# A change to a kernel

A Trainium2 kernel in raw Bass. Each change is traced through the code before it is run; then its result is given, and at the end why.

## The inputs

The reference program's inputs, by name, type and shape:

~~~text
x: float32 [32, 64, 128]
ctx_1024: float32 [32, 64, 128]
fside_BxSx3_0: float32 [32, 64, 3]
L0_attn_gain: float32 []
L0_attn_w_q: float32 [128, 128]
L0_attn_w_k: float32 [128, 128]
L0_attn_w_v: float32 [128, 128]
L0_attn_w_o: float32 [128, 128]
L0_xattn_Wq: float32 [128, 128]
L0_xattn_bq: float32 [128]
L0_xattn_Wk: float32 [128, 128]
L0_xattn_bk: float32 [128]
L0_xattn_Wv: float32 [128, 128]
L0_xattn_bv: float32 [128]
L0_xattn_Wo: float32 [128, 128]
L0_xattn_bo: float32 [128]
L0_ffn_w_gate: int32 [384, 128]
L0_ffn_w_up: int32 [384, 128]
L0_ffn_w_down: int32 [128, 384]
L1_attn_w_q: float32 [128, 128]
L1_attn_s_q: float32 []
L1_attn_b_q: float32 [128]
L1_attn_w_k: float32 [128, 128]
L1_attn_s_k: float32 []
L1_attn_b_k: float32 [128]
L1_attn_w_v: float32 [128, 128]
L1_attn_s_v: float32 []
L1_attn_b_v: float32 [128]
L1_attn_w_o: float32 [128, 128]
L1_attn_s_o: float32 []
L1_attn_b_o: float32 [128]
L1_xattn_Wq: float32 [128, 128]
L1_xattn_bq: float32 [128]
L1_xattn_Wk: float32 [128, 128]
L1_xattn_bk: float32 [128]
L1_xattn_Wv: float32 [128, 128]
L1_xattn_bv: float32 [128]
L1_xattn_Wo: float32 [128, 128]
L1_xattn_bo: float32 [128]
L1_xattn_P: float32 [16, 16]
L1_ffn_w_gate: float32 [384, 128]
L1_ffn_w_up: float32 [384, 128]
L1_ffn_w_down: float32 [128, 384]
L2_attn_w_attn: float32 [128, 384]
L2_attn_w_proj: float32 [128, 128]
L2_xattn_ln_m_g: float32 [128]
L2_xattn_ln_m_b: float32 [128]
L2_xattn_ln_l_g: float32 [128]
L2_xattn_ln_l_b: float32 [128]
L2_xattn_Wq: float32 [128, 1024]
L2_xattn_Wkv: float32 [128, 2048]
L2_xattn_Wout: float32 [1024, 128]
L2_ffn_base_w: float32 [128, 128]
L2_ffn_base_b: float32 [128]
L2_ffn_lora_A: float32 [8, 128, 16]
L2_ffn_lora_B: float32 [8, 16, 128]
L2_ffn_router_w: float32 [8, 128]
L2_ffn_router_b: float32 [8]
L3_attn_Wq: float32 [128, 128]
L3_attn_Wk: float32 [128, 128]
L3_attn_Wv: float32 [128, 128]
L3_attn_conv_q: float32 [128, 4]
L3_attn_conv_k: float32 [128, 4]
L3_attn_conv_v: float32 [128, 4]
L3_attn_Wb: float32 [128, 4]
L3_attn_fir_s: float32 [128, 3]
L3_attn_fir_m: float32 [128, 15]
L3_attn_fir_l: float32 [128, 64]
L3_attn_gW1: float32 [2688, 256]
L3_attn_gb1: float32 [256]
L3_attn_gW2: float32 [256, 20]
L3_attn_gb2: float32 [20]
L3_attn_log_tau: float32 [4]
L3_attn_eps_logit: float32 [4, 5]
L3_attn_norm_w: float32 [32]
L3_attn_Wo: float32 [128, 128]
L3_xattn_Wq: float32 [128, 128]
L3_xattn_bq: float32 [128]
L3_xattn_Wk: float32 [128, 128]
L3_xattn_bk: float32 [128]
L3_xattn_Wv: float32 [128, 128]
L3_xattn_bv: float32 [128]
L3_xattn_Wo: float32 [128, 128]
L3_xattn_bo: float32 [128]
L3_ffn_router_w: float32 [128, 8]
L3_ffn_w1: float32 [8, 128, 128]
L3_ffn_w2: float32 [8, 128, 128]
L3_ffn_shared_gate_up: float32 [128, 256]
L3_ffn_shared_down: float32 [128, 128]
L3_ffn_shared_gate_w: float32 [128, 1]
~~~

## The kernel

This version passes the check below. Parts that the changes do not touch are left out, as marked.

~~~python
from contextlib import ExitStack
import numpy as np
import concourse.bass as bass
from concourse import mybir
ALU = mybir.AluOpType
ACT = mybir.ActivationFunctionType
AX = mybir.AxisListType.X
F32 = mybir.dt.float32
I32 = mybir.dt.int32
P = 128
SEQ = 64
B = 32
NTOK = B * SEQ
NT = NTOK // P
NS = 2
TS = 2
ST = TS * P
SQ = ST // SEQ
NITER = NT // (NS * TS)
H, HD = 16, 8
GR = 4
V9 = HD + 1
H2, D2 = 16, 64
KV2 = 2 * SEQ
HID = 384
NE = 8
RND = 1.5 * 2.0 ** 23
ARENA = 8704
PERIODS = np.geomspace(0.01, 1.0, 4).astype(np.float32)
INV_FREQ = (2.0 * np.pi / PERIODS).astype(np.float32)
PI_A, PI_B = 6.28125, 0.0019340515136718750
PI_C = float(2 * np.pi - PI_A - PI_B)
# ... lines 33 to 49 left out
    rows = np.arange(8)[:, None]
# ... lines 51 to 62 left out
def offsets(widths):
    at, n = {}, 0
    for name, w in widths:
        at[name] = (n, w)
        n += w
    return at, n
CONST_W = [(n, a.shape[1]) for n, a in constants().items()]
A_W = [("L0a_gain", 1)] + [(f"L0x_{n}", w) for n, w in (("Wq", P), ("Wk", P), ("Wv", P), ("Wo", P), ("bq", 1),
# ... lines 71 to 75 left out
RAW_W = [("L0a_w", 4 * P), ("L1f_w", 9 * P)]
C_W = [("L2a_w", 3 * P), ("L2a_Wo", P), ("L2x_mg", 1), ("L2x_mb", 1), ("L2x_lg", 1), ("L2x_lb", 1),
# ... lines 78 to 84 left out
NSTAT = 20 * 256
CONST, NCONST = offsets(CONST_W)
AW, NAW = offsets(A_W)
RAW, NRAW = offsets(RAW_W)
CW, NCW = offsets(C_W)
class Queue:
    def __init__(self, eng, sem):
        self.eng, self.sem, self.n, self.known = eng, sem, 0, {}
    def mark(self, ins):
        self.n += 1
        ins.then_inc(self.sem, 1)
        return self, self.n
    def wait(self, *tokens):
        for t in tokens:
            if t is None:
                continue
            q, n = t
            if self.known.get(q, 0) < n:
                self.eng.wait_ge(q.sem, n)
                self.known[q] = n
    def do(self, after, fn, *a, **k):
        self.wait(*after)
        return self.mark(fn(*a, **k))
    def reset(self):
        self.n, self.known = 0, {}
def bc(ap, axis, n):
    u = ap.unsqueeze(axis)
    shape = list(u.shape)
    shape[axis] = n
    return u.to_broadcast(shape)
def decoder(nc, x, ctx_in, coords, const_d, aw_d, raw_d, intw_d, cw_d, stat_d, out):
    es = ExitStack()
    with es:
        def sb(name, shape, dt=F32):
            return es.enter_context(nc.sbuf_tensor(name, shape, dt))
        X = sb("X", [P, NT, P])
        CT = sb("CT", [P, NTOK])
        CN = sb("CN", [P, NTOK])
        ROT = sb("ROT", [P, 2, NTOK])
        XT = ROT[:, 0, :]
        CC = sb("CC", [P, NCONST])
        WA = sb("WA", [P, NAW])
        WC = sb("WC", [P, NCW])
# ... lines 128 to 131 left out
        AR = sb("AR", [P, NS, ARENA])
        MASKS = sb("MASKS", [P, 24])
        SM = sb("SM", [P, 64])
        PR5 = sb("PR5", [P, 44])
        PS = [es.enter_context(nc.psum_tensor(f"PS{s}", [P, 4, 512], F32)) for s in range(NS)]
        sems = [es.enter_context(nc.semaphore(f"s_{n}")) for n in ("pe", "act", "dve", "pool")]
        s_load = es.enter_context(nc.semaphore("s_load"))
        s_late = es.enter_context(nc.semaphore("s_late"))
        s_raw = es.enter_context(nc.semaphore("s_raw"))
        s_out = es.enter_context(nc.semaphore("s_out"))
        pe, act, dve, pool = queues = [Queue(e, s) for e, s in zip((nc.tensor, nc.scalar, nc.vector, nc.gpsimd), sems)]
        V, A, G, T = nc.vector, nc.scalar, nc.gpsimd, nc.tensor
        def sync_all():
            nc.all_engine_barrier(sems_to_clear=range(sems[0].num, sems[-1].num + 1))
            for q in queues:
                q.reset()
        def drain_all():
            last = [(q, q.n) for q in queues if q.n]
            for q in queues:
                q.wait(*last)
            nc.sync.wait_ge(sems[2], dve.n)
            sync_all()
        def cc(name):
            o, w = CONST[name]
            return CC[:, o:o + w]
        def wa(name):
            o, w = AW[name]
            return WA[:, o:o + w]
        def wc(name):
            o, w = CW[name]
            return WC[:, o:o + w]
        ident = cc("ident")
# ... lines 164 to 200 left out
        for st in streams:
            pool.do([], G.memset, st.v2[:, :, :], 0.0)
            ones = pool.do([], G.memset, st.on[:, :, :], 0.0)
        for st in streams:
# ... lines 205 to 223 left out
        b = pool.do([b], G.tensor_tensor, rstd[:, :], rstd[:, :], bc(cc("half_neg")[:, 0], 1, NT), ALU.pow)
# ... lines 225 to 228 left out
        for k, (src, ready, dst) in enumerate([(ctok, None, CT)] * 4 + [(cnt, b2, CN)] * 4):
            s, t0 = k % 2, 4 * (k % 4)
            pe.wait(ready, ev[s])
            for j in range(4):
                m = T.transpose(PS[s][:, 0, j * P:(j + 1) * P], src[:, t0 + j, :], ident)
# ... lines 234 to 240 left out
        a = pool.do([a], G.tensor_tensor, SM[:, 8:12], SM[:, 4:8], bc(cc("half_pos")[:, 0], 1, 4), ALU.pow)
# ... lines 242 to 287 left out
        def mask_columns(o, w, name, scaled):
            for k, (bias, scale, mask) in enumerate((("bq", "sq", "parity"), ("bk", "sk", "pair"))):
                for h in range(2):
                    mk = cc(mask)[:, h:h + 1]
                    if scaled:
                        dve.do([], V.tensor_tensor, MASKS[:, o + 4 * k + 2 * h:o + 4 * k + 2 * h + 1], mk,
                               w(f"{name}_{scale}"), ALU.mult)
                    else:
                        dve.do([], V.tensor_copy, MASKS[:, o + 4 * k + 2 * h:o + 4 * k + 2 * h + 1], mk)
                    dve.do([], V.tensor_tensor, MASKS[:, o + 4 * k + 2 * h + 1:o + 4 * k + 2 * h + 2], mk,
                           w(f"{name}_{bias}"), ALU.mult)
        mask_columns(0, wa, "L0x", False)
        mask_columns(8, wa, "L1a", True)
        drain_all()
        def norm(st, ready):
            for j in range(TS):
                a = dve.do([ready], V.bn_stats, st.bn[:, j, :], st.x[:, j, :])
            dve.wait(a)
            for j in range(TS):
                a = dve.do([], V.bn_aggr, st.mv[:, j, :], st.bn[:, j, :])
            a = pool.do([a], G.tensor_scalar, st.sc[:, 0:TS], st.mv[:, :, 1], 1e-5, None, ALU.add)
            a = pool.do([a], G.tensor_tensor, st.sc[:, 2:2 + TS], st.sc[:, 0:TS], cc("half_neg")[:, 0:TS], ALU.pow)
            yield
            for j in range(TS):
                a = dve.do([a], V.tensor_scalar, st.xn[:, j, :], st.x[:, j, :], st.mv[:, j, 0:1],
                           st.sc[:, 2 + j:3 + j], ALU.subtract, ALU.mult)
            pe.wait(a)
            for j in range(TS):
                m = T.transpose(st.ps[:, 0, j * P:(j + 1) * P], st.xn[:, j, :], ident)
            m = pe.mark(m)
            yield
            st.normed = act.do([m], A.copy, st.xt[:, :], st.ps[:, 0, 0:ST])
            yield
        def values(st, src, ready, weight, bank):
            pe.wait(ready)
            w4 = weight.rearrange("p (r g n) -> p r g n", r=GR, g=2)
            for q in range(SQ):
                for g in range(2):
                    m = T.matmul(st.ps[64 * g:64 * g + 64, bank, q * SEQ:(q + 1) * SEQ],
                                 lhsT=src[:, q * SEQ:(q + 1) * SEQ], rhs=w4[:, :, g, :], start=True, stop=True)
            m = pe.mark(m)
            for g in range(2):
                rows = slice(64 * g, 64 * g + 64)
                src_v = st.ps[rows, bank, 0:SQ * SEQ].rearrange("p (n h d) -> p n h d", h=2, d=HD)
                dst_v = st.v2[rows, :, :].rearrange("p n (h g k) -> p n h g k", h=2, g=2)[:, :, :, g, 0:HD]
                t = act.do([m], A.copy, dst_v, src_v)
            return t
        def softmax(st, n, width, E, mx, scale):
            sc3 = st.ps[:, :, :].rearrange("p r (a k) -> p (r a) k", k=width)
            e3 = E.rearrange("p (n k) -> p n k", k=width)
            a = dve.do([n], V.tensor_reduce, mx, sc3, AX, ALU.max)
            s = dve.do([a], V.tensor_tensor, e3, sc3, bc(mx, 2, width), ALU.subtract)
            e = act.do([s], A.activation, E, E, ACT.Exp, scale=scale)
            return s, e
        def weigh(st, AT, ready, v_ready, eps):
            pe.wait(ready, v_ready)
            for q in range(SQ):
                for r in range(GR):
                    o = ((q % 2) * GR + r) * 4 * V9
                    m = T.matmul(st.ps[:, q // 2, o:o + 4 * V9], lhsT=AT[:, (r * SQ + q) * P:(r * SQ + q + 1) * P],
                                 rhs=st.v2[:, q * GR + r, :], start=True, stop=True)
            m = pe.mark(m)
            yield
            rec = st.sc[:, 256:320].rearrange("p (b n c) -> p b n c", b=2, c=4)
            for b in range(2):
                o5 = st.ps[:, b, 0:8 * 4 * V9].rearrange("p (n c k) -> p n c k", c=4, k=V9)
                if eps:
                    a = dve.do([m], V.tensor_scalar, rec[:, b, :, :], o5[:, :, :, HD], eps, None, ALU.add)
                    a = dve.do([a], V.reciprocal, rec[:, b, :, :], rec[:, b, :, :])
                else:
                    a = dve.do([m], V.reciprocal, rec[:, b, :, :], o5[:, :, :, HD])
            for b in range(2):
                for h in range(2):
                    rows = slice(64 * h, 64 * h + 64)
                    o5 = st.ps[rows, b, 0:8 * 4 * V9].rearrange("p (n h g k) -> p n h g k", h=2, g=2, k=V9)
                    dst = st.on[rows, :, :].rearrange("p q (r g h d) -> p (q r) g h d", r=GR, g=2, h=2)
                    r4 = rec[rows, b, :, :].rearrange("p n (h g) -> p n h g", h=2)[:, :, h, :]
                    a = dve.do([a], V.tensor_tensor, dst[:, 8 * b:8 * b + 8, :, h, :], o5[:, :, h, :, 0:HD],
                               bc(r4, 3, HD), ALU.mult)
            st.weighed = a
            yield
        def project_out(st, weight, scale_v, bias_v, scale_o, res):
            pe.wait(st.weighed)
            for q in range(SQ):
                m = T.matmul(st.ps[:, 2, q * SEQ:(q + 1) * SEQ], lhsT=st.on[:, q, :], rhs=cc("fold"),
                             start=True, stop=True)
            m = pe.mark(m)
            if bias_v is None:
                a = act.do([m], A.copy, st.ot[:, :], st.ps[:, 2, 0:ST])
            else:
                a = act.do([m], A.activation, st.ot[:, :], st.ps[:, 2, 0:ST], ACT.Identity, scale=scale_v,
                           bias=bias_v)
            yield
            pe.wait(a)
            for j in range(TS):
                m = T.matmul(st.ps[:, 3, j * P:(j + 1) * P], lhsT=st.ot[:, j * P:(j + 1) * P], rhs=weight,
                             start=True, stop=True)
            m = pe.mark(m)
            y = st.ps[:, 3, 0:ST].rearrange("p (j d) -> p j d", d=P)
            st.done = dve.do([m, res[1]], V.scalar_tensor_tensor, st.x[:, :, :], y, scale_o, res[0],
                             ALU.mult, ALU.add)
            yield
        def attention(st, name, w, src, masks=None, mix=None, rope=None, scale_v=1.0, scale_o=1.0):
# ... lines 391 to 399 left out
            m = pe.mark(m)
            v_ready = values(st, src, st.normed, w(f"{name}_Wv"), 1)
            yield
            E, AT = ar[:, 4096:6144], ar[:, 6144:8192]
            mx = st.sc[:, 64:96]
            if mix is None:
                qm = ar[:, 0:2 * ST].rearrange("p (q h t) -> p q h t", q=SQ, h=2)
                km = ar[:, 2 * ST:4 * ST].rearrange("p (q h t) -> p q h t", q=SQ, h=2)
                if rope:
                    cs, r = rope
                    rq = ar[:, 4 * ST:8 * ST].rearrange("p (c n t) -> p c n t", c=2, n=2)
                    for c, biases in enumerate((("bq", "bk"), ("bqp", "bkp"))):
                        for k, bias in enumerate(biases):
                            a = dve.do([m, r], V.scalar_tensor_tensor, rq[:, c, k, :], ps[:, 2 * k, c * ST:(c + 1) * ST],
                                       w(f"{name}_{bias}"), cs[:, c, :], ALU.add, ALU.mult)
                    a = dve.do([a], V.tensor_tensor, rq[:, 0, :, :], rq[:, 0, :, :], rq[:, 1, :, :], ALU.add)
                    evs = []
                    for k, dst in enumerate((qm, km)):
                        for h in range(2):
                            mk = cc(("parity", "pair")[k])[:, h:h + 1]
                            src3 = rq[:, 0, k, :].rearrange("p (q t) -> p q t", q=SQ)
                            if h == 0:
                                evs.append(dve.do([a], V.tensor_scalar, dst[:, :, h, :], src3, mk, None, ALU.mult))
                            else:
                                evs.append(pool.do([a], G.tensor_scalar, dst[:, :, h, :], src3, mk, None, ALU.mult))
                else:
                    evs = []
                    for k, dst in enumerate((qm, km)):
                        for h in range(2):
                            o = masks + 4 * k + 2 * h
                            src3 = ps[:, 2 * k, 0:ST].rearrange("p (q t) -> p q t", q=SQ)
                            if k == 0:
                                evs.append(dve.do([m], V.tensor_scalar, dst[:, :, h, :], src3, MASKS[:, o:o + 1],
                                                  MASKS[:, o + 1:o + 2], ALU.mult, ALU.add))
                            else:
                                evs.append(act.do([m], A.activation, dst[:, :, h, :], src3, ACT.Identity,
                                                  scale=MASKS[:, o:o + 1], bias=MASKS[:, o + 1:o + 2]))
                yield
                pe.wait(v_ready, *evs)
                for q in range(SQ):
                    for r in range(GR):
                        rows = slice(32 * r, 32 * r + 32)
                        m = T.matmul(ps[:, r, q * P:(q + 1) * P], lhsT=qm[rows, q, :, :], rhs=km[rows, q, :, :],
                                     start=True, stop=True)
                m = pe.mark(m)
            else:
                qf, kf = E[:, 0:ST], E[:, ST:2 * ST]
                a = dve.do([m], V.tensor_scalar, qf, ps[:, 0, 0:ST], w(f"{name}_bq"), None, ALU.add)
                b = act.do([m], A.activation, kf, ps[:, 2, 0:ST], ACT.Identity, bias=w(f"{name}_bk"))
                qp = ar[:, 0:16 * ST].rearrange("p (q g t) -> p q g t", q=SQ, g=H)
                q3 = qf.rearrange("p (q t) -> p q t", q=SQ)
                ts = [None] * 3
                for g in range(H):
                    if g % 8 < 3:
                        ts[0] = pool.do([a], G.tensor_scalar, qp[:, :, g, :], q3, mix[:, g:g + 1], None, ALU.mult)
                    elif g % 8 < 6:
                        ts[1] = dve.do([a], V.tensor_scalar, qp[:, :, g, :], q3, mix[:, g:g + 1], None, ALU.mult)
                    else:
                        ts[2] = act.do([a], A.activation, qp[:, :, g, :], q3, ACT.Copy, scale=mix[:, g:g + 1])
                yield
                pe.wait(v_ready, b, *ts)
                for q in range(SQ):
                    for g in range(H // 2):
                        o = q * P + (g % 2) * SEQ
                        m = T.matmul(ps[:, g // 2, o:o + SEQ], lhsT=qp[:, q, 2 * g:2 * g + 2, :],
                                     rhs=kf[:, q * SEQ:(q + 1) * SEQ], start=True, stop=True)
                m = pe.mark(m)
            yield
            s, e = softmax(st, m, SEQ, E, mx, float(1 / np.sqrt(np.float32(HD))))
            yield
            pe.wait(s, e)
            for n in range(SQ * GR):
                m = T.transpose(ps[:, n // 4, (n % 4) * P:(n % 4 + 1) * P], E[:, n * P:(n + 1) * P], ident)
            m = pe.mark(m)
            yield
            p2 = ps[:, :, :].rearrange("p r n -> p (r n)")
            c1 = act.do([m], A.copy, AT[:, 0:1024], p2[:, 0:1024])
            c2 = dve.do([m], V.tensor_copy, AT[:, 1024:2048], p2[:, 1024:2048])
            yield
            pe.wait(c1)
            yield from weigh(st, AT, c2, v_ready, None)
            yield from project_out(st, w(f"{name}_Wo"), scale_v, w(f"{name}_bv"), scale_o, (st.xb[:, :, :], xb))
        def l0_attention(st):
            yield from norm(st, st.done)
            ps, ar = st.ps, st.ar
            pe.wait(st.normed)
# ... lines 486 to 491 left out
            qk = ar[:, 0:512].rearrange("p (j n d) -> p j n d", j=TS, d=HD)
            sq = ar[:, 512:1024].rearrange("p (j n d) -> p j n d", j=TS, d=HD)
            vt = ar[:, 1024:1024 + ST]
            pq = ps[:, 0:TS, 0:2 * P].rearrange("p j (n d) -> p j n d", d=HD)
            a = act.do([m], A.square, sq, pq)
            vt_ready = act.do([m], A.copy, vt, ps[:, 2, 0:ST])
            ss = st.sc[:, 64:128].rearrange("p (j n) -> p j n", j=TS)
            a = dve.do([a], V.tensor_reduce, ss, sq, AX, ALU.add)
            a = pool.do([a], G.tensor_scalar, ss, ss, 1.0 / HD, None, ALU.mult)
            a = pool.do([a], G.tensor_tensor, ss, ss, bc(bc(cc("half_pos")[:, 0], 1, 2 * H), 1, TS), ALU.pow)
            yield
            a = dve.do([a], V.tensor_scalar, ss, ss, 1e-4, None, ALU.add)
            a = dve.do([a], V.reciprocal, ss, ss)
            a = dve.do([a], V.tensor_tensor, qk, pq, bc(ss, 3, HD), ALU.mult)
            qf = ar[:, 0:512].rearrange("p (j n) -> p j n", j=TS)
            pe.wait(a)
            for q in range(SQ):
                rows = slice(SEQ * (q % 2), SEQ * (q % 2) + SEQ)
                m = T.matmul(ps[:, q % 2, (q // 2) * P:(q // 2 + 1) * P], lhsT=qf[rows, q // 2, 0:P],
                             rhs=qf[rows, q // 2, P:2 * P], start=True, stop=True)
            m = pe.mark(m)
# ... lines 513 to 568 left out
        def l2_attention(st):
# ... lines 570 to 581 left out
            a = dve.do([m], V.tensor_scalar, lo, qk, 0.0, None, ALU.min)
            a = act.do([a], A.activation, lo, lo, ACT.Exp)
            a = dve.do([a], V.scalar_tensor_tensor, f, qk, 0.0, lo, ALU.max, ALU.add)
            dst = ar[:, 1024:2048].rearrange("p (k q h t) -> p k q h t", k=2, q=SQ, h=2)
            evs = []
            for k in range(2):
                for h in range(2):
                    eng, on = ((dve, V), (pool, G))[k]
                    mk = cc(("parity", "pair")[k])[:, h:h + 1]
                    evs.append(eng.do([a], on.tensor_scalar, dst[:, k, :, h, :],
                                      f[:, k * ST:(k + 1) * ST].rearrange("p (q t) -> p q t", q=SQ), mk, None, ALU.mult))
            yield
            pe.wait(v_ready, *evs)
            for q in range(SQ):
                for r in range(GR):
                    rows = slice(32 * r, 32 * r + 32)
                    m = T.matmul(ps[:, r, q * P:(q + 1) * P], lhsT=dst[rows, 1, q, :, :], rhs=dst[rows, 0, q, :, :],
                                 start=True, stop=True)
            m = pe.mark(m)
            AT = ar[:, 6144:8192]
            a = dve.do([m], V.tensor_tensor, AT.rearrange("p (n k) -> p n k", k=P),
                       ps[:, :, :].rearrange("p r (q k) -> p (r q) k", k=P), bc(cc("causal"), 1, GR * SQ), ALU.mult)
            yield
            yield from weigh(st, AT, a, v_ready, 1e-6)
            yield from project_out(st, wc("L2a_Wo"), 1.0, None, 1.0, (st.x[:, :, :], st.done))
        def l2_cross(st):
            yield from norm(st, st.done)
            ps, ar = st.ps, st.ar
            for j in range(TS):
# ... lines 611 to 615 left out
            a = pool.do([a], G.tensor_tensor, st.sc[:, 2:2 + TS], st.sc[:, 0:TS], cc("half_neg")[:, 0:TS], ALU.pow)
# ... lines 617 to 619 left out
            E = ar[:, 6400:8448]
            AT = ar[:, 2048:4096]
# ... lines 622 to 636 left out
            for half in range(TS):
# ... lines 638 to 640 left out
                for c in range(8):
                    m = T.matmul(ps[:, c // 4, (c % 4) * P:(c % 4 + 1) * P], lhsT=wc("L2x_Wq")[:, c * P:(c + 1) * P],
                                 rhs=kvt[:, :, SEQ:KV2], start=True, stop=True)
                m = pe.mark(m)
                for h in range(2):
                    rows = slice(64 * h, 64 * h + 64)
                    src = ps[rows, 0:2, :].rearrange("p b (n t) -> p (b n) t", t=SEQ)
                    dst = qB[rows, :, :, :, :].rearrange("p c q h t -> p (c q) h t")[:, :, h, :]
                    q_ready = dve.do([m, z1], V.tensor_copy, dst, src)
                yield
                for q in range(2):
                    b0 = 2 - 2 * q
                    pe.wait(q_ready)
                    for n in range(2):
                        m = T.matmul(ps[:, b0 + n, :], lhsT=kvt[:, q, :],
                                     rhs=wc("L2x_Wkv")[:, 1024 + 512 * n:1536 + 512 * n], start=True, stop=True)
                    m = pe.mark(m)
                    src = ps[:, b0:b0 + 2, :].rearrange("p b (n d) -> p (b n) d", d=D2)
                    dst = vB[:, q, :].rearrange("p (h k) -> p h k", k=D2 + 1)[:, :, 0:D2]
                    v_ready = act.do([m, z2], A.copy, dst, src)
                    yield
                pe.wait(v_ready)
                for c in range(8):
                    m = T.matmul(ps[:, c // 2, (c % 2) * 256:(c % 2) * 256 + 256], lhsT=wc("L2x_Wkv")[:, c * P:(c + 1) * P],
                                 rhs=kvt, start=True, stop=True)
                m = pe.mark(m)
                p2 = ps[:, :, :].rearrange("p b n -> p (b n)")
                kf = ar[:, 2048:4096]
                k1 = act.do([m], A.copy, kf[:, 0:1024], p2[:, 0:1024])
                k2 = dve.do([m], V.tensor_copy, kf[:, 1024:2048], p2[:, 1024:2048])
                yield
                pe.wait(k1, k2)
                for q in range(2):
                    for c in range(8):
                        m = T.matmul(ps[:, 2 * q + c // 4, (c % 4) * P:(c % 4 + 1) * P], lhsT=qB[:, c, q, :, :],
                                     rhs=kB[:, c, q * KV2:(q + 1) * KV2], start=True, stop=True)
                m = pe.mark(m)
                yield
                s, e = softmax(st, m, KV2, E, st.sc[:, 64:80], D2 ** -0.5)
                yield
                pe.wait(s, e)
                for n in range(16):
                    m = T.transpose(ps[:, n // 4, (n % 4) * P:(n % 4 + 1) * P], E[:, n * P:(n + 1) * P], ident)
                m = pe.mark(m)
                c1 = act.do([m], A.copy, AT[:, 0:1024], p2[:, 0:1024])
                c2 = dve.do([m], V.tensor_copy, AT[:, 1024:2048], p2[:, 1024:2048])
                yield
                pe.wait(c1, c2)
                for q in range(2):
                    for h in range(H2):
                        o = (q * 8 + h // 2) * P + (h % 2) * 64
                        b, n = h // 7, (h % 7) * (D2 + 1)
                        m = T.matmul(ps[64 * q:64 * q + 64, b, n:n + D2 + 1], lhsT=AT[:, o:o + 64],
                                     rhs=vB[:, q, h * (D2 + 1):(h + 1) * (D2 + 1)], start=True, stop=True)
                m = pe.mark(m)
                yield
                O, OT = E[:, 0:1024], E[:, 1024:2048]
# ... lines 698 to 720 left out
                yield
        def ranks(st, lg, ready, ties, gt, cnt):
            le = bc(lg, 3, NE)
            lj = bc(lg, 2, NE)
            a = dve.do([ready], V.tensor_tensor, gt, lj, le, ALU.is_gt)
            if ties is not None:
                b = dve.do([ready], V.tensor_tensor, ties, lj, le, ALU.is_equal)
                b = dve.do([b], V.tensor_tensor, ties, ties,
                           bc(cc("before").rearrange("p (e j) -> p e j", e=NE), 1, TS), ALU.mult)
                a = dve.do([a, b], V.tensor_tensor, gt, gt, ties, ALU.add)
            return dve.do([a], V.tensor_reduce, cnt, gt, AX, ALU.add)
        def l2_ffn(st):
# ... lines 733 to 736 left out
            N = P + NE
# ... lines 738 to 854 left out
        def l3_attention(st):
# ... lines 856 to 904 left out
            for k in range(2):
                for j in range(TS):
                    m = T.matmul(ps[:, 2, 16 + (k * TS + j) * 4:16 + (k * TS + j) * 4 + 4],
                                 lhsT=sq[:, k * ST + j * P:k * ST + (j + 1) * P], rhs=cc("headsel"), start=True, stop=True)
            m = pe.mark(m)
            ss = sc[:, 16:32].rearrange("p (k h j) -> p k h j", k=2, j=TS)
            r = dve.do([m], V.tensor_scalar, ss.rearrange("p k h j -> p k j h"),
                       ps[:, 2, 16:32].rearrange("p (k j h) -> p k j h", k=2, h=4), 1e-6, None, ALU.add)
            rr = sc[:, 32:48].rearrange("p (k h j) -> p k h j", k=2, j=TS)
            r2 = pool.do([r], G.tensor_tensor, sc[:, 32:48], sc[:, 16:32], bc(cc("half_neg")[:, 0], 1, 16), ALU.pow)
            dd = sc[:, 48:56].rearrange("p (h j) -> p h j", j=TS)
            br = sc[:, 56:64].rearrange("p (h j) -> p h j", j=TS)
            d = dve.do([r], V.reciprocal, dd, ss[:, 1, :, :])
            d = dve.do([d, b], V.tensor_tensor, dd, dd, beta, ALU.mult)
            b2 = dve.do([r2, b], V.tensor_tensor, br, rr[:, 1, :, :], beta, ALU.mult)
            first = True
            for n, (K, o) in enumerate(((3, 0), (15, 3), (64, 18))):
                f4 = fir[:, n * ST:(n + 1) * ST].rearrange("p (q t) -> p q t", q=SQ)
                for tap in range(K):
                    src = vp[:, :, 64 - K + tap:128 - K + tap]
                    wt = wc("L3a_fir")[:, o + tap:o + tap + 1]
                    if tap == 0:
                        fa = dve.do([f], V.tensor_scalar, f4, src, wt, None, ALU.mult)
                    else:
                        fa = dve.do([fa], V.scalar_tensor_tensor, f4, src, wt, f4, ALU.mult, ALU.add)
                yield
            pe.wait(fa)
            for j in range(TS):
                for n in range(4):
                    src = (fir[:, n * ST + j * P:n * ST + (j + 1) * P] if n < 3 else v_t[:, j * P:(j + 1) * P])
                    m = T.transpose(ps[:, j, n * P:(n + 1) * P], src, ident)
            m = pe.mark(m)
            for j in range(TS):
# ... lines 938 to 948 left out
            yv, zv, wv = (ar[:, D0 + 4864 + 256 * n:D0 + 5120 + 256 * n].rearrange("p (n k) -> p n k", k=32)
                          for n in range(3))
            pe.wait(p1, p2)
            for j in range(TS):
                for h in range(4):
# ... lines 954 to 1033 left out
            stt = sc[:, 320:480].rearrange("p (n s) -> p n s", s=4)
            raw3 = sc[:, 480:600].rearrange("p (s n) -> p s n", s=3)
            s_ = act.do([a], A.square, pr, ar[:, 1536:2816])
            b = dve.do([a], V.tensor_reduce, raw3[:, 0, :], p4, AX, ALU.add)
            c = dve.do([a], V.tensor_reduce, raw3[:, 2, :], p4, AX, ALU.add, apply_absolute_value=True)
            e = dve.do([s_], V.tensor_reduce, raw3[:, 1, :], pr.rearrange("p (n d) -> p n d", d=32), AX, ALU.add)
            for k, src in enumerate((b, e, c)):
                a = dve.do([src], V.tensor_scalar, stt[:, :, k], raw3[:, k, :], 1.0 / 32, None, ALU.mult)
            c = pool.do([e, a], G.tensor_tensor, stt[:, :, 3], raw3[:, 1, :], bc(cc("half_pos")[:, 0], 1, 40), ALU.pow)
            yield
            pe.wait(c, a)
            for j in range(TS):
                m = T.transpose(ps[0:80, 0, j * P:(j + 1) * P], sc[:, 320 + 80 * j:400 + 80 * j], ident)
            m = pe.mark(m)
            sT = ar[0:80, D0 + 1280:D0 + 1280 + ST]
            a = act.do([m], A.copy, sT, ps[0:80, 0, 0:ST])
            pe.wait(a)
            for c in range(2):
# ... lines 1052 to 1085 left out
            for j in range(TS):
                prj = pr[:, 640 * j:640 * j + 640]
                pw = lg[:, j, :].rearrange("p (h c) -> p c h", c=5)
                b = dve.do([a], V.tensor_tensor, prj.rearrange("p (c h d) -> p c h d", c=5, h=4),
                           paths[:, j, :, :].rearrange("p c (h d) -> p c h d", h=4), bc(pw, 3, 32), ALU.mult)
                b = dve.do([b], V.tensor_reduce, o_[:, j * P:(j + 1) * P], prj.rearrange("p (c n) -> p n c", c=5), AX, ALU.add)
            yield
            oh = o_.rearrange("p (n d) -> p n d", d=32)
            sq2 = ar[:, D0 + 2304:D0 + 2560]
            a = act.do([b], A.square, sq2, o_)
            a = dve.do([a], V.tensor_reduce, mx, sq2.rearrange("p (n d) -> p n d", d=32), AX, ALU.add)
            a = dve.do([a], V.tensor_scalar, mx, mx, 1.0 / 32, 1e-5, ALU.mult, ALU.add)
            a = pool.do([a], G.tensor_tensor, mx, mx, bc(cc("half_neg")[:, 0], 1, 8), ALU.pow)
            a = dve.do([a], V.tensor_tensor, oh, oh, bc(mx, 2, 32), ALU.mult)
            a = dve.do([a], V.tensor_tensor, oh, oh, bc(wc("L3a_nw"), 1, 8), ALU.mult)
            pe.wait(a)
            for j in range(TS):
                m = T.transpose(ps[:, 3, j * P:(j + 1) * P], o_[:, j * P:(j + 1) * P], ident)
            m = pe.mark(m)
            a = act.do([m], A.copy, st.ot[:, :], ps[:, 3, 0:ST])
            yield
            pe.wait(a)
# ... lines 1108 to 1114 left out
        def alternate(gens, lag):
            live = [[k * lag, g] for k, g in enumerate(gens)]
            while live:
                for item in list(live):
                    if item[0] > 0:
                        item[0] -= 1
                    elif next(item[1], "end") == "end":
                        live.remove(item)
# ... lines 1123 to 1143 left out
        U = flat[:, 0:6144].rearrange("p (k n) -> p k n", k=3)
        Gt = flat[:, 6144:12288].rearrange("p (k n) -> p k n", k=3)
        XQ = [flat[:, 12288 + 512 * n:12800 + 512 * n] for n in range(2)]
        TH = [flat[:, 13312 + 1536 * n:14848 + 1536 * n].rearrange("p (k n) -> p k n", k=3) for n in range(2)]
        NC = 4
        CH = NTOK // NC
        AM = sb("AM", [P, 16])
        SCB = sb("SCB", [P, 16])
        row = sb("row", [1, P])
        top = sb("top", [1, 1])
        bank = [PS[n // 4][:, n % 4, :] for n in range(8)]
        def global_scale(col, ready, dst, factor=None):
            pe.wait(ready)
            m = pe.mark(T.transpose(bank[7][0:1, 0:P], col, ident))
            a = dve.do([m], V.tensor_reduce, top[:, :], bank[7][0:1, 0:P], AX, ALU.max)
# ... lines 1159 to 1168 left out
        def chunk(t, c):
            return t[:, :, c * CH:(c + 1) * CH]
# ... lines 1171 to 1175 left out
        u_w, g_w = [None] * NC, [None] * NC
        for c in range(NC):
# ... lines 1178 to 1193 left out
            a = dve.do([g_w[c]], V.tensor_reduce, AM[:, 5 + c:6 + c], chunk(Gt, c), mybir.AxisListType.XY, ALU.max,
                       apply_absolute_value=True)
        a = dve.do([a], V.tensor_reduce, AM[:, 9:11], AM[:, 1:9].rearrange("p (a b) -> p a b", a=2), AX, ALU.max)
        pe.wait(*evac)
        su = global_scale(AM[:, 9:10], a, 2)
        sg = global_scale(AM[:, 10:11], su, 4)
        for c in range(NC):
            u, g, th_ = chunk(U, c), chunk(Gt, c), TH[c % 2]
            a = act.do([sg], A.activation, u, u, ACT.Identity, scale=SCB[:, 3:4], bias=cc("round"))
            u_w[c] = pool.do([a], G.tensor_scalar, u, u, RND, None, ALU.subtract)
            a = dve.do([sg], V.tensor_scalar, g, g, SCB[:, 5:6], RND, ALU.mult, ALU.add)
            a = dve.do([a], V.tensor_scalar, g, g, RND, SCB[:, 4:5], ALU.subtract, ALU.mult)
            a = act.do([a, g_w[c - 2] if c >= 2 else None], A.activation, th_, g, ACT.Tanh, scale=0.5)
            a = dve.do([a], V.tensor_scalar, th_, th_, 32768.0, 32768.0 + RND, ALU.mult, ALU.add)
            a = dve.do([a], V.tensor_scalar, th_, th_, RND, 65535.0, ALU.subtract, ALU.min)
            g_w[c] = dve.do([a], V.scalar_tensor_tensor, g, th_, 1.0 / 65536, g, ALU.mult, ALU.mult)
            a = dve.do([g_w[c]], V.tensor_reduce, AM[:, 1 + c:2 + c], g, mybir.AxisListType.XY, ALU.max,
                       apply_absolute_value=True)
        a = dve.do([a], V.tensor_reduce, AM[:, 9:10], AM[:, 1:5], AX, ALU.max)
# ... lines 1213 to 1294 left out
def kernel(**inputs):
# ... lines 1296 to 1299 left out
    def rows(vec):
        return np.broadcast_to(np.reshape(vec, (1, -1)), (P, np.size(vec)))
    def col(vec):
        return np.reshape(vec, (P, 1))
    def chunks(a):
        return a.reshape(-1, P, a.shape[1]).transpose(1, 0, 2).reshape(P, -1)
    def pack(table, widths):
        parts = [table[n] for n, _ in widths]
        for p_, (n, w) in zip(parts, widths):
            assert p_.shape == (P, w), (n, p_.shape, w)
        return np.ascontiguousarray(np.concatenate(parts, axis=1))
# ... lines 1311 to 1358 left out
    aps = [nc.dram_tensor(n, a.shape, mybir.dt.from_np(a.dtype), kind="ExternalInput").ap() for n, a in arrays.items()]
    out = nc.dram_tensor("out_0", (NTOK, P), F32, kind="ExternalOutput").ap()
# ... lines 1361 to 1364 left out
~~~

## The check

Each version is built for the chip and then run in the instruction-level simulator with its race detector on. The run must end, and the outputs must be finite and agree with the reference within bounds. A version can fail by a data race, a semaphore race, a deadlock, NaN or inf, wrong values, a read of memory that it has not written, or a refusal by the build. The simulator fills memory that was never written with NaN and refuses most reads of bytes that still belong to an earlier tile.

## Change 1, to the kernel above

~~~diff
--- before.py
+++ after.py
@@ -332,17 +332,43 @@
                 dst_v = st.v2[rows, :, :].rearrange("p n (h g k) -> p n h g k", h=2, g=2)[:, :, :, g, 0:HD]
                 t = act.do([m], A.copy, dst_v, src_v)
             return t
-        def softmax(st, n, width, E, mx, scale):
-            sc3 = st.ps[:, :, :].rearrange("p r (a k) -> p (r a) k", k=width)
-            e3 = E.rearrange("p (n k) -> p n k", k=width)
-            a = dve.do([n], V.tensor_reduce, mx, sc3, AX, ALU.max)
-            s = dve.do([a], V.tensor_tensor, e3, sc3, bc(mx, 2, width), ALU.subtract)
-            e = act.do([s], A.activation, E, E, ACT.Exp, scale=scale)
-            return s, e
+        def softmax(st, scored, width, E, AT, scale):
+            ps, exps, copies = st.ps, [], []
+            for r in range(GR):
+                n = 512 // width
+                sc3 = ps[:, r, :].rearrange("p (a k) -> p a k", k=width)
+                er = E[:, 512 * r:512 * r + 512]
+                mx = st.sc[:, 64 + 8 * r:64 + 8 * r + n]
+                a = dve.do([scored[r]], V.tensor_reduce, mx, sc3, AX, ALU.max)
+                a = dve.do([a], V.tensor_tensor, er.rearrange("p (a k) -> p a k", k=width), sc3, bc(mx, 2, width),
+                           ALU.subtract)
+                exps.append(act.do([a], A.activation, er, er, ACT.Exp, scale=scale))
+                if r % 2:
+                    yield
+            for r in range(GR):
+                pe.wait(exps[r])
+                for n in range(4):
+                    m = T.transpose(ps[:, r, n * P:(n + 1) * P], E[:, (4 * r + n) * P:(4 * r + n + 1) * P], ident)
+                m = pe.mark(m)
+                on, fn = ((act, A.copy), (dve, V.tensor_copy))[r % 2]
+                copies.append(on.do([m], fn, AT[:, 512 * r:512 * r + 512], ps[:, r, :]))
+                if r % 2:
+                    yield
+            return copies
+        def rsqrt(y, x_, tmp, ready):
+            yi, xi = y.bitcast(I32), x_.bitcast(I32)
+            a = dve.do([ready], V.tensor_scalar, yi, xi, 1, None, ALU.logical_shift_right)
+            a = dve.do([a], V.tensor_scalar, yi, yi, -1, 0x5f3759df, ALU.mult, ALU.add)
+            for _ in range(3):
+                a = dve.do([a], V.tensor_tensor, tmp, y, x_, ALU.mult)
+                a = dve.do([a], V.scalar_tensor_tensor, tmp, tmp, -0.5, y, ALU.mult, ALU.mult)
+                a = dve.do([a], V.scalar_tensor_tensor, y, tmp, 1.5, y, ALU.add, ALU.mult)
+            return a
         def weigh(st, AT, ready, v_ready, eps):
-            pe.wait(ready, v_ready)
-            for q in range(SQ):
-                for r in range(GR):
+            pe.wait(v_ready, ready[0], ready[1])
+            for r in range(GR):
+                pe.wait(ready[r])
+                for q in range(SQ):
                     o = ((q % 2) * GR + r) * 4 * V9
                     m = T.matmul(st.ps[:, q // 2, o:o + 4 * V9], lhsT=AT[:, (r * SQ + q) * P:(r * SQ + q + 1) * P],
                                  rhs=st.v2[:, q * GR + r, :], start=True, stop=True)
@@ -401,7 +427,6 @@
             v_ready = values(st, src, st.normed, w(f"{name}_Wv"), 1)
             yield
             E, AT = ar[:, 4096:6144], ar[:, 6144:8192]
-            mx = st.sc[:, 64:96]
             if mix is None:
                 qm = ar[:, 0:2 * ST].rearrange("p (q h t) -> p q h t", q=SQ, h=2)
                 km = ar[:, 2 * ST:4 * ST].rearrange("p (q h t) -> p q h t", q=SQ, h=2)
@@ -421,7 +446,7 @@
                             if h == 0:
                                 evs.append(dve.do([a], V.tensor_scalar, dst[:, :, h, :], src3, mk, None, ALU.mult))
                             else:
-                                evs.append(pool.do([a], G.tensor_scalar, dst[:, :, h, :], src3, mk, None, ALU.mult))
+                                evs.append(act.do([a], A.activation, dst[:, :, h, :], src3, ACT.Copy, scale=mk))
                 else:
                     evs = []
                     for k, dst in enumerate((qm, km)):
@@ -436,48 +461,40 @@
                                                   scale=MASKS[:, o:o + 1], bias=MASKS[:, o + 1:o + 2]))
                 yield
                 pe.wait(v_ready, *evs)
-                for q in range(SQ):
-                    for r in range(GR):
-                        rows = slice(32 * r, 32 * r + 32)
-                        m = T.matmul(ps[:, r, q * P:(q + 1) * P], lhsT=qm[rows, q, :, :], rhs=km[rows, q, :, :],
-                                     start=True, stop=True)
-                m = pe.mark(m)
+                scored = []
+                for r0 in (0, 2):
+                    for q in range(SQ):
+                        for r in (r0, r0 + 1):
+                            rows = slice(32 * r, 32 * r + 32)
+                            m = T.matmul(ps[:, r, q * P:(q + 1) * P], lhsT=qm[rows, q, :, :], rhs=km[rows, q, :, :],
+                                         start=True, stop=True)
+                    scored += [pe.mark(m)] * 2
             else:
-                qf, kf = E[:, 0:ST], E[:, ST:2 * ST]
+                qf, kf = AT[:, 0:ST], AT[:, ST:2 * ST]
                 a = dve.do([m], V.tensor_scalar, qf, ps[:, 0, 0:ST], w(f"{name}_bq"), None, ALU.add)
                 b = act.do([m], A.activation, kf, ps[:, 2, 0:ST], ACT.Identity, bias=w(f"{name}_bk"))
                 qp = ar[:, 0:16 * ST].rearrange("p (q g t) -> p q g t", q=SQ, g=H)
                 q3 = qf.rearrange("p (q t) -> p q t", q=SQ)
-                ts = [None] * 3
+                ts = []
                 for g in range(H):
-                    if g % 8 < 3:
-                        ts[0] = pool.do([a], G.tensor_scalar, qp[:, :, g, :], q3, mix[:, g:g + 1], None, ALU.mult)
-                    elif g % 8 < 6:
-                        ts[1] = dve.do([a], V.tensor_scalar, qp[:, :, g, :], q3, mix[:, g:g + 1], None, ALU.mult)
+                    if g % 8 < 5:
+                        ts.append(dve.do([a], V.tensor_scalar, qp[:, :, g, :], q3, mix[:, g:g + 1], None, ALU.mult))
                     else:
-                        ts[2] = act.do([a], A.activation, qp[:, :, g, :], q3, ACT.Copy, scale=mix[:, g:g + 1])
-                yield
-                pe.wait(v_ready, b, *ts)
-                for q in range(SQ):
-                    for g in range(H // 2):
-                        o = q * P + (g % 2) * SEQ
-                        m = T.matmul(ps[:, g // 2, o:o + SEQ], lhsT=qp[:, q, 2 * g:2 * g + 2, :],
-                                     rhs=kf[:, q * SEQ:(q + 1) * SEQ], start=True, stop=True)
-                m = pe.mark(m)
-            yield
-            s, e = softmax(st, m, SEQ, E, mx, float(1 / np.sqrt(np.float32(HD))))
-            yield
-            pe.wait(s, e)
-            for n in range(SQ * GR):
-                m = T.transpose(ps[:, n // 4, (n % 4) * P:(n % 4 + 1) * P], E[:, n * P:(n + 1) * P], ident)
-            m = pe.mark(m)
-            yield
-            p2 = ps[:, :, :].rearrange("p r n -> p (r n)")
-            c1 = act.do([m], A.copy, AT[:, 0:1024], p2[:, 0:1024])
-            c2 = dve.do([m], V.tensor_copy, AT[:, 1024:2048], p2[:, 1024:2048])
-            yield
-            pe.wait(c1)
-            yield from weigh(st, AT, c2, v_ready, None)
+                        ts.append(act.do([a], A.activation, qp[:, :, g, :], q3, ACT.Copy, scale=mix[:, g:g + 1]))
+                yield
+                pe.wait(v_ready, b)
+                scored = []
+                for r in range(GR):
+                    pe.wait(*ts[4 * r:4 * r + 4])
+                    for q in range(SQ):
+                        for g in (2 * r, 2 * r + 1):
+                            o = q * P + (g % 2) * SEQ
+                            m = T.matmul(ps[:, r, o:o + SEQ], lhsT=qp[:, q, 2 * g:2 * g + 2, :],
+                                         rhs=kf[:, q * SEQ:(q + 1) * SEQ], start=True, stop=True)
+                    scored.append(pe.mark(m))
+            yield
+            copies = yield from softmax(st, scored, SEQ, E, AT, float(1 / np.sqrt(np.float32(HD))))
+            yield from weigh(st, AT, copies, v_ready, None)
             yield from project_out(st, w(f"{name}_Wo"), scale_v, w(f"{name}_bv"), scale_o, (st.xb[:, :, :], xb))
         def l0_attention(st):
             yield from norm(st, st.done)
@@ -497,10 +514,10 @@
             vt_ready = act.do([m], A.copy, vt, ps[:, 2, 0:ST])
             ss = st.sc[:, 64:128].rearrange("p (j n) -> p j n", j=TS)
             a = dve.do([a], V.tensor_reduce, ss, sq, AX, ALU.add)
-            a = pool.do([a], G.tensor_scalar, ss, ss, 1.0 / HD, None, ALU.mult)
-            a = pool.do([a], G.tensor_tensor, ss, ss, bc(bc(cc("half_pos")[:, 0], 1, 2 * H), 1, TS), ALU.pow)
-            yield
-            a = dve.do([a], V.tensor_scalar, ss, ss, 1e-4, None, ALU.add)
+            yield
+            a = rsqrt(st.sc[:, 256:320], st.sc[:, 64:128], st.sc[:, 320:384], a)
+            a = dve.do([a], V.tensor_tensor, st.sc[:, 64:128], st.sc[:, 64:128], st.sc[:, 256:320], ALU.mult)
+            a = dve.do([a], V.tensor_scalar, ss, ss, float(1 / np.sqrt(HD)), 1e-4, ALU.mult, ALU.add)
             a = dve.do([a], V.reciprocal, ss, ss)
             a = dve.do([a], V.tensor_tensor, qk, pq, bc(ss, 3, HD), ALU.mult)
             qf = ar[:, 0:512].rearrange("p (j n) -> p j n", j=TS)
@@ -586,23 +603,28 @@
             evs = []
             for k in range(2):
                 for h in range(2):
-                    eng, on = ((dve, V), (pool, G))[k]
                     mk = cc(("parity", "pair")[k])[:, h:h + 1]
-                    evs.append(eng.do([a], on.tensor_scalar, dst[:, k, :, h, :],
-                                      f[:, k * ST:(k + 1) * ST].rearrange("p (q t) -> p q t", q=SQ), mk, None, ALU.mult))
+                    src3 = f[:, k * ST:(k + 1) * ST].rearrange("p (q t) -> p q t", q=SQ)
+                    if k == 0:
+                        evs.append(dve.do([a], V.tensor_scalar, dst[:, k, :, h, :], src3, mk, None, ALU.mult))
+                    else:
+                        evs.append(act.do([a], A.activation, dst[:, k, :, h, :], src3, ACT.Copy, scale=mk))
             yield
             pe.wait(v_ready, *evs)
-            for q in range(SQ):
-                for r in range(GR):
-                    rows = slice(32 * r, 32 * r + 32)
-                    m = T.matmul(ps[:, r, q * P:(q + 1) * P], lhsT=dst[rows, 1, q, :, :], rhs=dst[rows, 0, q, :, :],
-                                 start=True, stop=True)
-            m = pe.mark(m)
             AT = ar[:, 6144:8192]
-            a = dve.do([m], V.tensor_tensor, AT.rearrange("p (n k) -> p n k", k=P),
-                       ps[:, :, :].rearrange("p r (q k) -> p (r q) k", k=P), bc(cc("causal"), 1, GR * SQ), ALU.mult)
-            yield
-            yield from weigh(st, AT, a, v_ready, 1e-6)
+            masked = []
+            for r0 in (0, 2):
+                for q in range(SQ):
+                    for r in (r0, r0 + 1):
+                        rows = slice(32 * r, 32 * r + 32)
+                        m = T.matmul(ps[:, r, q * P:(q + 1) * P], lhsT=dst[rows, 1, q, :, :], rhs=dst[rows, 0, q, :, :],
+                                     start=True, stop=True)
+                m = pe.mark(m)
+                for r in (r0, r0 + 1):
+                    masked.append(dve.do([m], V.tensor_tensor, AT[:, 512 * r:512 * r + 512].rearrange("p (n k) -> p n k", k=P),
+                                         ps[:, r, :].rearrange("p (q k) -> p q k", k=P), bc(cc("causal"), 1, SQ), ALU.mult))
+            yield
+            yield from weigh(st, AT, masked, v_ready, 1e-6)
             yield from project_out(st, wc("L2a_Wo"), 1.0, None, 1.0, (st.x[:, :, :], st.done))
         def l2_cross(st):
             yield from norm(st, st.done)
@@ -647,10 +669,13 @@
                     src = ps[rows, 0:2, :].rearrange("p b (n t) -> p (b n) t", t=SEQ)
                     dst = qB[rows, :, :, :, :].rearrange("p c q h t -> p (c q) h t")[:, :, h, :]
                     q_ready = dve.do([m, z1], V.tensor_copy, dst, src)
-                yield
+                p2 = ps[:, :, :].rearrange("p b n -> p (b n)")
+                kf = ar[:, 2048:4096]
+                prev = None
                 for q in range(2):
                     b0 = 2 - 2 * q
-                    pe.wait(q_ready)
+                    if q:
+                        pe.wait(q_ready)
                     for n in range(2):
                         m = T.matmul(ps[:, b0 + n, :], lhsT=kvt[:, q, :],
                                      rhs=wc("L2x_Wkv")[:, 1024 + 512 * n:1536 + 512 * n], start=True, stop=True)
@@ -658,34 +683,32 @@
                     src = ps[:, b0:b0 + 2, :].rearrange("p b (n d) -> p (b n) d", d=D2)
                     dst = vB[:, q, :].rearrange("p (h k) -> p h k", k=D2 + 1)[:, :, 0:D2]
                     v_ready = act.do([m, z2], A.copy, dst, src)
-                    yield
-                pe.wait(v_ready)
-                for c in range(8):
-                    m = T.matmul(ps[:, c // 2, (c % 2) * 256:(c % 2) * 256 + 256], lhsT=wc("L2x_Wkv")[:, c * P:(c + 1) * P],
-                                 rhs=kvt, start=True, stop=True)
-                m = pe.mark(m)
-                p2 = ps[:, :, :].rearrange("p b n -> p (b n)")
-                kf = ar[:, 2048:4096]
-                k1 = act.do([m], A.copy, kf[:, 0:1024], p2[:, 0:1024])
-                k2 = dve.do([m], V.tensor_copy, kf[:, 1024:2048], p2[:, 1024:2048])
-                yield
-                pe.wait(k1, k2)
+                    prev = (v_ready, prev)
+                yield
+                keys = []
+                for n, (b0, after) in enumerate(((2, prev[1][0]), (0, v_ready))):
+                    pe.wait(after)
+                    for c in range(4):
+                        m = T.matmul(ps[:, b0 + c // 2, (c % 2) * 256:(c % 2) * 256 + 256],
+                                     lhsT=wc("L2x_Wkv")[:, (4 * n + c) * P:(4 * n + c + 1) * P], rhs=kvt,
+                                     start=True, stop=True)
+                    m = pe.mark(m)
+                    on, fn = ((dve, V.tensor_copy), (act, A.copy))[n]
+                    keys.append(on.do([m], fn, kf[:, 1024 * n:1024 * n + 1024], p2[:, 512 * b0:512 * b0 + 1024]))
+                yield
+                pe.wait(*keys)
+                scored = []
                 for q in range(2):
                     for c in range(8):
                         m = T.matmul(ps[:, 2 * q + c // 4, (c % 4) * P:(c % 4 + 1) * P], lhsT=qB[:, c, q, :, :],
                                      rhs=kB[:, c, q * KV2:(q + 1) * KV2], start=True, stop=True)
-                m = pe.mark(m)
-                yield
-                s, e = softmax(st, m, KV2, E, st.sc[:, 64:80], D2 ** -0.5)
-                yield
-                pe.wait(s, e)
-                for n in range(16):
-                    m = T.transpose(ps[:, n // 4, (n % 4) * P:(n % 4 + 1) * P], E[:, n * P:(n + 1) * P], ident)
-                m = pe.mark(m)
-                c1 = act.do([m], A.copy, AT[:, 0:1024], p2[:, 0:1024])
-                c2 = dve.do([m], V.tensor_copy, AT[:, 1024:2048], p2[:, 1024:2048])
-                yield
-                pe.wait(c1, c2)
+                        if c % 4 == 3:
+                            scored.append(pe.mark(m))
+                yield
+                pe_last = scored[-1]
+                act.wait(pe_last)
+                copies = yield from softmax(st, scored, KV2, E, AT, D2 ** -0.5)
+                pe.wait(*copies)
                 for q in range(2):
                     for h in range(H2):
                         o = (q * 8 + h // 2) * P + (h % 2) * 64
@@ -911,7 +934,7 @@
             r = dve.do([m], V.tensor_scalar, ss.rearrange("p k h j -> p k j h"),
                        ps[:, 2, 16:32].rearrange("p (k j h) -> p k j h", k=2, h=4), 1e-6, None, ALU.add)
             rr = sc[:, 32:48].rearrange("p (k h j) -> p k h j", k=2, j=TS)
-            r2 = pool.do([r], G.tensor_tensor, sc[:, 32:48], sc[:, 16:32], bc(cc("half_neg")[:, 0], 1, 16), ALU.pow)
+            r2 = rsqrt(sc[:, 32:48], sc[:, 16:32], sc[:, 256:272], r)
             dd = sc[:, 48:56].rearrange("p (h j) -> p h j", j=TS)
             br = sc[:, 56:64].rearrange("p (h j) -> p h j", j=TS)
             d = dve.do([r], V.reciprocal, dd, ss[:, 1, :, :])
@@ -927,6 +950,8 @@
                         fa = dve.do([f], V.tensor_scalar, f4, src, wt, None, ALU.mult)
                     else:
                         fa = dve.do([fa], V.scalar_tensor_tensor, f4, src, wt, f4, ALU.mult, ALU.add)
+                    if tap % 8 == 7:
+                        yield
                 yield
             pe.wait(fa)
             for j in range(TS):
@@ -1039,7 +1064,8 @@
             e = dve.do([s_], V.tensor_reduce, raw3[:, 1, :], pr.rearrange("p (n d) -> p n d", d=32), AX, ALU.add)
             for k, src in enumerate((b, e, c)):
                 a = dve.do([src], V.tensor_scalar, stt[:, :, k], raw3[:, k, :], 1.0 / 32, None, ALU.mult)
-            c = pool.do([e, a], G.tensor_tensor, stt[:, :, 3], raw3[:, 1, :], bc(cc("half_pos")[:, 0], 1, 40), ALU.pow)
+            c = rsqrt(sc[:, 112:152], raw3[:, 1, :], sc[:, 152:192], e)
+            c = dve.do([c], V.tensor_tensor, stt[:, :, 3], raw3[:, 1, :], sc[:, 112:152], ALU.mult)
             yield
             pe.wait(c, a)
             for j in range(TS):
@@ -1095,8 +1121,8 @@
             a = act.do([b], A.square, sq2, o_)
             a = dve.do([a], V.tensor_reduce, mx, sq2.rearrange("p (n d) -> p n d", d=32), AX, ALU.add)
             a = dve.do([a], V.tensor_scalar, mx, mx, 1.0 / 32, 1e-5, ALU.mult, ALU.add)
-            a = pool.do([a], G.tensor_tensor, mx, mx, bc(cc("half_neg")[:, 0], 1, 8), ALU.pow)
-            a = dve.do([a], V.tensor_tensor, oh, oh, bc(mx, 2, 32), ALU.mult)
+            a = rsqrt(sc[:, 112:120], mx, sc[:, 120:128], a)
+            a = dve.do([a], V.tensor_tensor, oh, oh, bc(sc[:, 112:120], 2, 32), ALU.mult)
             a = dve.do([a], V.tensor_tensor, oh, oh, bc(wc("L3a_nw"), 1, 8), ALU.mult)
             pe.wait(a)
             for j in range(TS):
@@ -1200,7 +1226,7 @@
         for c in range(NC):
             u, g, th_ = chunk(U, c), chunk(Gt, c), TH[c % 2]
             a = act.do([sg], A.activation, u, u, ACT.Identity, scale=SCB[:, 3:4], bias=cc("round"))
-            u_w[c] = pool.do([a], G.tensor_scalar, u, u, RND, None, ALU.subtract)
+            u_w[c] = dve.do([a], V.tensor_scalar, u, u, RND, None, ALU.subtract)
             a = dve.do([sg], V.tensor_scalar, g, g, SCB[:, 5:6], RND, ALU.mult, ALU.add)
             a = dve.do([a], V.tensor_scalar, g, g, RND, SCB[:, 4:5], ALU.subtract, ALU.mult)
             a = act.do([a, g_w[c - 2] if c >= 2 else None], A.activation, th_, g, ACT.Tanh, scale=0.5)
~~~

### Trace

1. Hunks in order.
- `softmax` becomes a generator. It works per bank r (0..3), on `E` and `AT` chunks of 512, with `mx` at `st.sc` 64+8r; it now also does the transposes and the copies to `AT`.
- `rsqrt` is new: a VectorE bit trick with three Newton steps.
- `weigh` runs r outermost and takes a list `ready`.
- `attention`: local `mx` is dropped, the rope mask moves from Pool to ScalarE, scores are marked per bank (pairs), `qf`/`kf` move from `E` to `AT`, `ts` becomes 16 tokens, and softmax is called with `yield from`.
- `l0_attention`: Pool `pow` becomes `rsqrt` on sc 256:320, tmp 320:384.
- `l2_attention`: the Pool mask moves to ScalarE; scores and the causal multiply go per bank pair.
- `l2_cross`: the `q_ready` wait is kept only for q=1; keys are split over banks 2,3 then 0,1; scores are marked per bank.
- `l3_attention`: three `pow` become `rsqrt` (sc 256:272, 112:152, 152:192, 112:128), and the FIR loop gains yields.
- The last hunk's chunk loop: `u_w[c]` moves from Pool to VectorE.

2. `softmax`, width 64. For r=0, `sc3` is bank 0 as 8 groups of 64 and `mx` is 64:72; r=3 gives bank 3 and 88:96. With width 128, n=4, r=3 uses 88:92. The subtract waits on the reduce before it through `dve.do([a])`. Could a transpose into bank r meet the subtract that reads it? `pe.wait(exps[r])` follows an Exp that waited on that subtract, so the order carries through although the old explicit `s` wait is gone. For r=0, PE then writes bank 0 while VectorE may be on bank 3, a different bank. Copy r waits on the mark after its four transposes. All four `copies` are returned through the generator's `return`, and both callers use `yield from`.

3. `weigh`. `o` and the lhsT index `(r*SQ+q)*P` are unchanged: for r=2, q=3 the chunk is 1408:1536, inside copy 2's 1024:1536. Outputs go to banks `q // 2`, 0 and 1. Their last readers are copies 0 and 1, both awaited before the loop; copies 2 and 3 are awaited at r=2 and r=3. Every matmul has `start=True, stop=True`, so clearing bits across the bank loses no partial sum. `project_out` writes banks 2 and 3 later, after PE has passed those waits.

4. Non-mix scores. For r0=0, q=0..3, r=0,1: banks 0 and 1 get columns q*128; the mark is on the last matmul and stands for both. The Trainium skill's tensor engine page states that matmuls start and complete in program order, so that one mark covers the group. Row tile r writes bank r only, so no two row tiles share a bank. Banks 0, 1 and 2 were released by `pe.wait(v_ready, *evs)`. The list has four entries, as softmax needs.

5. Mix scores. `qp` fills ar 0:4096, `E` 4096:6144, `AT` 6144:8192. `qf` is now 6144:6400 and `kf` 6400:6656. Would copy 0, writing `AT` 0:512, overwrite `kf` early? Copy 0 waits on transposes that follow all score matmuls on PE, and PE waited for all 16 `ts` that read `qf`. Bank r takes g=2r, 2r+1, that is heads 4r..4r+3, exactly `ts[4 * r:4 * r + 4]`; r=3 takes 12..15. Bank 0's reader `a` comes before `ts[0]`; bank 2's reader is `b`; bank 1's is `v_ready`. The earlier write into `AT` waits on `m`, which follows every earlier PE read of that area.

6. ScalarE masks. `ACT.Copy, scale=mk` has the form already used with `mix[:, g:g + 1]`; a per-partition scale operand is legal in SBUF. Each waits on VectorE's `a`, and `evs` carries the new ScalarE tokens to PE.

7. `rsqrt` values. The logical shift is exact in raw-bit mode. `-1*yi + 0x5f3759df` runs in fp32: the skill's VectorE page says integers are exact only below 2^24, so the seed is off by some hundred units at most, around 1e-5 relative. Three Newton steps `y = (1.5 - 0.5*x*y*y)*y` remove that and reach fp32 rounding. At x=0 the seed is about 1.3e19, grows by 1.5 three times and stays finite, and the later product with x is 0. In L0, `ss*rsqrt(ss)/sqrt(8) + 1e-4` equals the old sqrt(ss/8) + 1e-4. In L3 the half-negative powers become `rsqrt` itself and the half-positive one becomes x times `rsqrt`. Each step waits on its token, so no same-engine stale read arises.

8. Scratch in sc. 256:320 also serves as `rec` in `weigh`, written later by the same VectorE queue with waits. Printed L3 ranges are 16:64, 320:480 and 480:600, so 256:272 and 112:192 miss them. The places of `beta` and `mx` in L3 are left out, so an overlap cannot be checked.

9. `l2_attention`. Masked r reads bank r after its pair's mark; PE's second pair writes banks 2,3 meanwhile. `weigh` awaits masked 0 and 1 before rewriting banks 0 and 1, then 2 and 3. `bc(cc("causal"), 1, SQ)` gives 4 by 128, matching the 512 chunk.

10. `l2_cross` values. q=0 uses b0=2 and now skips `q_ready`, which reads banks 0,1. Does anything still read banks 2,3? On the second half, the old wait also covered every earlier VectorE instruction. The weighted outputs fall in banks 0..2 (`h // 7`). Their readers, the projection, and the second half's first waits are in lines 698 to 720 and 638 to 640, left out; that point stays open. q=1 (banks 0,1) still waits for `q_ready`.

11. `l2_cross` keys. `prev` ends as (v_ready of q=1, (v_ready of q=0, None)), so `prev[1][0]` releases banks 2,3. n=0 puts c=0..3 in banks 2,3 and copies p2 1024:2048 to kf 0:1024; n=1 puts c=4..7 in banks 0,1 and copies p2 0:1024 to kf 1024:2048. The order matches the old layout. Scores wait on both keys and mark banks 0,1,2,3 in turn. `AT` shares ar 2048:4096 with `kf`, yet copy 0 waits on transposes issued after the last score. `act.wait(pe_last)` names a token already issued. The output matmuls follow `pe.wait(*copies)`.

12. Yields and the last hunk's loop. Every wait names a token marked earlier in the build order, so the waits form no cycle, and extra yields only change interleaving; the printed per-stream buffers are separate. `u_w[c]` is still a token; VectorE's subtract waits on ScalarE's `a`.

13. Weighing. No printed line yields a fault. The riskiest printed access is the copy into `AT` over live `kf`, closed by `copies.append(on.do([m], ...))` behind PE's in-order scores. What remains is the missing `q_ready` wait before banks 2,3 on the second half, and unseen sc ranges, either of which could give a race or wrong values. The forecast is a pass.

Verdict before the run: it passes the check (chance of passing: 72 in 100).

### Result

The version passed the check.

## Why change 1 passed

A near version produced NaN or inf:

~~~text
NonfiniteError: sc0 has 10 nonfinite elements, 0.1953125%
~~~

From that version to this one:

~~~diff
--- before.py
+++ after.py
@@ -361,6 +361,6 @@
             a = dve.do([a], V.tensor_scalar, yi, yi, -1, 0x5f3759df, ALU.mult, ALU.add)
             for _ in range(3):
-                a = dve.do([a], V.tensor_tensor, tmp, y, y, ALU.mult)
-                a = dve.do([a], V.scalar_tensor_tensor, tmp, tmp, -0.5, x_, ALU.mult, ALU.mult)
+                a = dve.do([a], V.tensor_tensor, tmp, y, x_, ALU.mult)
+                a = dve.do([a], V.scalar_tensor_tensor, tmp, tmp, -0.5, y, ALU.mult, ALU.mult)
                 a = dve.do([a], V.scalar_tensor_tensor, y, tmp, 1.5, y, ALU.add, ALU.mult)
             return a
~~~

The passing result turns on zero inputs to `rsqrt`. In L3 it runs on `raw3[:, 1, :]`, a sum of squares with no epsilon added.

At x = 0 the shift gives 0, so the seed is, within fp32 rounding of the integer, the bit pattern `0x5f3759df`, about 1.32e19. The line `V.tensor_tensor, tmp, y, x_, ALU.mult` forms y times 0 first. `tmp` stays 0, y only grows by 1.5 a trip to about 4.5e19, and the later product with x is 0.

The near version formed `y, y` first. Trip one gives about 1.7e38, which fits fp32. Trip two squares about 1.98e19 to roughly 3.9e38, above the fp32 limit of about 3.4e38: infinity, and infinity times `x_` = 0 is NaN.

The message fits: 10 elements at 0.1953125% means 5120, or 128 partitions by 40 columns. Only the call with `sc[:, 112:152]` and tmp `sc[:, 152:192]` is 40 wide; the others are 64, 16 and 8. That the ten inputs are exactly zero is likely, not printed. The rule comes from the code's arithmetic and the message. The chip was not run.

The trace in hindsight. The forecast was right. Step 7 came nearest: it took x = 0 and followed y to a finite value, but wrote the update as `0.5*x*y*y` and did not test the order of the products, the one thing the near version changes. Step 13 instead named `kf` under `AT` as the riskiest access; that closure holds.

Steps 8 and 10 rested on left-out lines, and step 13 carried their doubts. The simulator's pass settles, for its run, the missing `q_ready` wait before banks 2,3 and the unseen sc ranges; for the chip both stay open.

To carry over. When a power is replaced by a bit-trick reciprocal root, run its iteration at input 0, taking each intermediate product in the written order, and compare it with the fp32 limit.
